# A change to a kernel

A Trainium2 kernel in raw Bass. Each change is traced through the code before it is run; then its result is given, and at the end why.

## The inputs

The reference program's inputs, by name, type and shape:

~~~text
x: float32 [4, 256, 256]
ctx_512: float32 [4, 64, 64]
g_xattn: float32 [4]
g_ffn: float32 [4]
L0_xattn_Wq: float32 [2048, 256]
L0_xattn_w_kc_q: float32 [16, 128, 192]
L0_xattn_w_kc_kv: float32 [16, 128, 64]
L0_xattn_W_qr: float32 [16, 192, 64]
L0_xattn_W_kr: float32 [16, 64, 64]
L0_xattn_Wo: float32 [256, 2048]
L0_ffn_gate_w: float32 [16, 256]
L0_ffn_gate_b: float32 [16]
L0_ffn_w1: float32 [16, 176, 256]
L0_ffn_b1: float32 [16, 176]
L0_ffn_w2: float32 [16, 256, 176]
L0_ffn_b2: float32 [16, 256]
L0_ffn_w3: float32 [16, 176, 256]
L0_ffn_b3: float32 [16, 176]
L0_ffn_ws1: float32 [352, 256]
L0_ffn_bs1: float32 [352]
L0_ffn_ws2: float32 [256, 352]
L0_ffn_bs2: float32 [256]
L0_ffn_ws3: float32 [352, 256]
L0_ffn_bs3: float32 [352]
L1_xattn_Wq: float32 [2048, 256]
L1_xattn_w_kc_q: float32 [16, 128, 192]
L1_xattn_w_kc_kv: float32 [16, 128, 64]
L1_xattn_W_qr: float32 [16, 192, 64]
L1_xattn_W_kr: float32 [16, 64, 64]
L1_xattn_Wo: float32 [256, 2048]
L1_ffn_w1: float32 [1024, 256]
L1_ffn_b1: float32 [1024]
L1_ffn_w2: float32 [256, 1024]
L1_ffn_b2: float32 [256]
L2_xattn_Wq: float32 [256, 256]
L2_xattn_Wkv_expand: float32 [512, 64]
L2_xattn_Wout: float32 [256, 256]
L2_ffn_weight: float32 [256, 256]
L2_ffn_bias: float32 [256]
L3_xattn_Wq: float32 [256, 256]
L3_xattn_Wkv_expand: float32 [512, 64]
L3_xattn_Wout: float32 [256, 256]
L3_ffn_gate_w: float32 [256, 8]
L3_ffn_w_gate_up: float32 [8, 256, 1024]
L3_ffn_w_down: float32 [8, 512, 256]
L3_ffn_shared_gate_up: float32 [256, 1024]
L3_ffn_shared_down: float32 [512, 256]
~~~

## The kernel

This version passes the check below. Parts that the changes do not touch are left out, as marked.

~~~python
from contextlib import ExitStack
import numpy as np
import concourse.bass as bass
from concourse import mybir
P = 128
F32 = mybir.dt.float32
F32R = mybir.dt.float32r
BF16 = mybir.dt.bfloat16
ALU = mybir.AluOpType
ACT = mybir.ActivationFunctionType
AX = mybir.AxisListType.X
B, S, D = 4, 256, 256
L, DC = 64, 64
T = B * S // P
TB = S // P
KD = D // P
H = 16
NP = H // 2
HALF = B * S // 2
MAGIC = 12582912.0
MASKED = -2.0 ** 127
ROT, CQ, R, K = 96, 192, 64, 128
# ... lines 23 to 33 left out
        self.sem, self.n, self.grow = sem, 0, None
# ... lines 35 to 38 left out
    def wait(self, eng, n=None):
# ... lines 40 to 47 left out
def mm3(pe, out, a, b, first=True, last=True):
    pe.matmul(out, a[0], b[0], start=first, stop=False)
    pe.matmul(out, a[0], b[1], start=False, stop=False)
    return pe.matmul(out, a[1], b[0], start=False, stop=last)
def program(nc, A, out):
    with ExitStack() as top:
        phase = [""]
        def sbuf(ctx, name, shape, dt=F32):
            return ctx.enter_context(nc.sbuf_tensor(phase[0] + name, shape, dt))
        def split(ctx, name, shape):
            return sbuf(ctx, name + "_hi", shape, F32R), sbuf(ctx, name + "_lo", shape, F32R)
        def psum(ctx, name, shape, dt=F32):
            return ctx.enter_context(nc.psum_tensor(phase[0] + name, shape, dt))
        used = []
        def sem(ctx, name):
            used.append(nc.alloc_semaphore(phase[0] + name))
            return used[-1]
# ... lines 65 to 68 left out
        X = sbuf(top, "X", [P, T, D])
        XN = sbuf(top, "XN", [P, T, D])
        XT = split(top, "XT", [P, KD, B * S])
        IDENT = sbuf(top, "IDENT", [P, P])
        IDENTB = sbuf(top, "IDENTB", [P, P], BF16)
        ONES = sbuf(top, "ONES", [P, P])
        EPS = sbuf(top, "EPS", [P, 1])
        GATE = sbuf(top, "GATE", [P, 8])
# ... lines 77 to 82 left out
        MASK = sbuf(top, "CAUSAL", [P, L], BF16)
        xt = (XT[0], XT[1])
        def measure(dve, stats, t):
            dve.bn_stats(STATS[:, t, :], X[:, t, :]).then_inc(stats, 1)
            dve.wait_ge(stats, t + 1)
            dve.bn_aggr(MOM[:, t, :], STATS[:, t, :])
# ... lines 89 to 104 left out
                def _(sp):
                    for dst, src in ((graw, "gates"), (IDENT, "ident"), (kvt, "kvT"), (kvs, "kvT_swapped"), (kcos, "kcos"), (ksin, "ksin")):
                        sp.dma_start(dst[:, :], A[src]).then_inc(loaded, 16)
                    sp.dma_start(X[:, :, :], A["x"].rearrange("(t p) d -> p t d", p=P)).then_inc(x_loaded, 16)
                    sp.wait_ge(x_loaded, 16)
                @block.scalar
                def _(act):
                    act.wait_ge(loaded, 96)
                    act.activation(GATE[:, :], graw[:, :], ACT.Tanh).then_inc(gates_done, 1)
                @block.gpsimd
                def _(pool):
                    pool.memset(EPS[:, :], 1e-5)
                    pool.memset(ONES[:, :], 1.0)
                    pool.memset(maskf[:, :], 0.0).then_inc(mask_steps, 1)
                    pool.wait_ge(mask_steps, 1)
                    pool.affine_select(out=maskf[:, :], in_=maskf[:, :], compare_op=ALU.is_ge, fill=MASKED, base=0, pattern=[[-1, L]], channel_multiplier=1).then_inc(mask_steps, 1)
# ... lines 121 to 187 left out
        def latent_rope(Y, AT):
            o_qr, o_kr, o_ck, o_wo, width = pair_columns(0)
            with ExitStack() as ctx:
# ... lines 191 to 202 left out
                def wide(ap):
                    return ap.rearrange("p (n l) -> p n l", l=L)
                QB = psum(ctx, "QB", [P, 4, 512])
# ... lines 206 to 222 left out
                scored = sem(ctx, "scored")
                scores_out, scores_turned = sem(ctx, "scores_out"), sem(ctx, "scores_turned")
                smax = sem(ctx, "row_max")
                shifted = sem(ctx, "shifted")
                expd = sem(ctx, "exponentials")
                ssum = sem(ctx, "row_sums")
                normed = sem(ctx, "probabilities")
                turned = sem(ctx, "turned")
# ... lines 231 to 255 left out
                    def _(sp):
                        sp.dma_start(W[:, :], A["L0_pairs"][0]).then_inc(w_in, 16)
                        sp.dma_start(COS[:, :, :], A["qcos"]).then_inc(tables, 16)
                        sp.dma_start(SIN[:, :, :], A["qsin"]).then_inc(tables, 16)
                        with sp.Fori(1, NP) as p:
                            sp.wait_ge(w_lo[2], p)
                            sp.dma_start(W[:, :], A["L0_pairs"][bass.ds(p, 1), :, :].rearrange("a p n -> (a p) n")).then_inc(w_in, 16)
# ... lines 263 to 268 left out
                        def add(p, u):
                            pool.wait_ge(rope_mul, 8 * p + 2 * (u + 1))
                            pool.tensor_tensor(RP[:, u % 2, 0, :], RP[:, u % 2, 0, :], RP[:, u % 2, 3, :], ALU.add).then_inc(rope_add, 1)
                            pool.tensor_tensor(RP[:, u % 2, 1, :], RP[:, u % 2, 1, :], RP[:, u % 2, 2, :], ALU.add).then_inc(rope_add, 1)
# ... lines 273 to 316 left out
                        def scores(p, half, first=False):
                            act.wait_ge(scored, 4 * p + 3 + half)
                            if not first:
                                act.wait_ge(turned, p)
                            act.activation(PROB[:, half * HALF:(half + 1) * HALF], ST[:, half, :], ACT.Copy).then_inc(scores_out, 1)
# ... lines 322 to 391 left out
                        def sums(p):
                            dve.wait_ge(expd, p + 1)
                            dve.tensor_reduce(SM[:, 1, :], wide(DIFF), AX, ALU.add).then_inc(ssum, 1)
                            dve.wait_ge(ssum, 2 * p + 1)
                            dve.reciprocal(SM[:, 2, :], SM[:, 1, :]).then_inc(ssum, 1)
# ... lines 397 to 487 left out
                        def turn(p):
                            pe.wait_ge(normed, p + 1)
                            for t in range(T):
                                last = pe.transpose(TR[:, t // 4, (t % 4) * P:(t % 4 + 1) * P], PROB[:, t * P:(t + 1) * P], IDENT[:, :])
                            last.then_inc(turned, 1)
# ... lines 493 to 526 left out
                out_ps, added, stats = sem(ctx, "out_in_psum"), sem(ctx, "added"), sem(ctx, "measured")
# ... lines 528 to 555 left out
                    def _(act):
                        for n in range(B * ROUNDS):
                            b, r = divmod(n, ROUNDS)
                            act.wait_ge(z_ps, n + 1)
                            if b >= 2:
                                act.wait_ge(out_ps, TB * (b - 1))
                            act.activation(Z[0][:, b % 2, 2 * r * D:2 * (r + 1) * D], ZP[:, n % 4, :], ACT.Copy).then_inc(z_hi, 1)
# ... lines 563 to 580 left out
        def experts(tag, gate, NE, NC, E, TOP, biased):
# ... lines 582 to 585 left out
            with ExitStack() as ctx:
# ... lines 587 to 604 left out
                DN = psum(ctx, "DN", [P, 4, 512])
# ... lines 606 to 625 left out
                ct_turned, ct_hi, ct_lo = (sem(ctx, f"{tag}_ct_{s}") for s in ("turned", "hi", "lo"))
# ... lines 627 to 634 left out
                with nc.Block() as block:
# ... lines 636 to 723 left out
                    def _(dve):
# ... lines 725 to 796 left out
                        def add(e, half, final=False):
# ... lines 798 to 851 left out
                    def _(pe):
# ... lines 853 to 855 left out
                        for half in range(2):
                            at = slice(half * HALF, (half + 1) * HALF)
# ... lines 858 to 860 left out
                        def up(e, k, first):
# ... lines 862 to 866 left out
                            for mat, bank in ((0, G), (1, U)):
                                for c in range(KD):
                                    at = slice((2 * c + mat) * P, (2 * c + mat + 1) * P)
# ... lines 870 to 923 left out
        def latent_chain(GS, Y, W):
            o_qr, o_kr, o_ck, o_wo, width = pair_columns(1)
            with ExitStack() as ctx:
# ... lines 927 to 930 left out
                PB = psum(ctx, "PB", [P, 4, 512])
                NB = psum(ctx, "NB", [P, 4, 512])
                nrm = norm(ctx, "a1", [NB[:, j, :] for j in range(4)])
# ... lines 934 to 936 left out
                w_hi, w_lo = sem(ctx, "w_hi"), sem(ctx, "w_lo")
                in_ps, part_hi, part_lo = sem(ctx, "in_psum"), sem(ctx, "part_hi"), sem(ctx, "part_lo")
                STEPS = 2 + 2 + 4 + 2 + 4
# ... lines 940 to 952 left out
                with nc.Block() as block:
                    @block.sync
                    def _(sp):
                        for g in range(ROUNDS):
                            for c, cols in enumerate(SECTIONS):
                                if g > 0:
                                    sp.wait_ge(w_lo, NS * (g - 1) + c + 1)
                                sp.dma_start(W[:, :, cols], A["L1_pairs"][2 * g:2 * g + 2, :, cols].rearrange("a p n -> p a n")).then_inc(w_in[c], 16)
                    @block.gpsimd
                    def _(pool):
                        with pool.Fori(0, ROUNDS) as g:
                            for c, cols in enumerate(SECTIONS):
                                pool.wait_ge(w_hi, NS * g + c + 1)
                                pool.tensor_tensor(WS[1][:, :, cols], W[:, :, cols], WS[0][:, :, cols].bitcast(F32), ALU.subtract).then_inc(w_lo, 1)
                    @block.scalar
                    def _(act):
# ... lines 969 to 972 left out
                        def step(g, last=False):
                            for s in range(STEPS):
                                rows, n, dst = place(s, g)
# ... lines 976 to 990 left out
                    def _(dve):
                        nrm["vector"](dve)
                        nrm["vector_low"](dve)
                        with dve.Fori(0, ROUNDS) as g:
                            for s in range(STEPS):
                                rows, n, dst = place(s, g)
# ... lines 997 to 999 left out
                                else:
                                    src = PB[:, s % 4, :].rearrange("p (k b l) -> p k b l", k=KD, b=B)
                                    dve.tensor_tensor(g_parts(s, g, 1), src, g_parts(s, g, 0).bitcast(F32), ALU.subtract).then_inc(part_lo, 1)
                    @block.tensor
                    def _(pe):
# ... lines 1005 to 1007 left out
                        def step(g, first=False):
                            def free(s, need=None):
                                n = (s - 4 if s >= 4 else (s - 2 if s < 2 else s - 6)) if need is None else max(need, s - 4)
                                if not (first and n < 0):
                                    pe.wait_ge(part_lo, STEPS * g + n + 1)
                            pe.wait_ge(w_lo, NS * g + 1)
# ... lines 1014 to 1023 left out
                            pe.wait_ge(w_lo, NS * g + 2)
# ... lines 1025 to 1030 left out
                            pe.wait_ge(w_lo, NS * g + 3)
# ... lines 1032 to 1038 left out
                                last.then_inc(in_ps, 1)
                            pe.wait_ge(w_lo, NS * g + 4)
                            for s in range(10, 14):
                                h = s - 10
                                free(s, need=8 + h // 2)
                                for k in range(KD):
                                    last = mm3(pe, PB[:, s % 4, k * 256:(k + 1) * 256], w(h // 2, O_WQ + D * (h % 2) + P * k, P), (VV[0][:, h, :], VV[1][:, h, :]))
                                last.then_inc(in_ps, 1)
# ... lines 1047 to 1144 stand in the diff
                DIFF = XN[:, :, :].rearrange("p t d -> p (t d)").rearrange("p (a n) -> p a n", a=2)
                PROB = sbuf(ctx, "PROB", [P, 2, H * L])
                AT = split(ctx, "ATT", [P, 2, NP * P])
                SM = sbuf(ctx, "SM", [P, 2, 3, H])
                SC = psum(ctx, "SC", [P, 2, 512])
                TR = psum(ctx, "TR", [P, 2, 512])
                ZP = psum(ctx, "ZP", [P, 2, 512])
                OP = psum(ctx, "OP", [P, 2, 512])
                scored = sem(ctx, f"{tag}_scored")
                smax, shifted, expd, ssum, normed = (sem(ctx, f"{tag}_{s}") for s in ("row_max", "shifted", "exponentials", "row_sums", "probabilities"))
                turned, at_hi, at_lo = (sem(ctx, f"{tag}_{s}") for s in ("turned", "at_hi", "at_lo"))
                z_ps, z_hi, z_lo = (sem(ctx, f"{tag}_{s}") for s in ("z_in_psum", "z_hi", "z_lo"))
                out_ps, added = sem(ctx, f"{tag}_out_in_psum"), sem(ctx, f"{tag}_added")
                stats = sem(ctx, f"{tag}_stats")
# ... lines 1159 to 1162 left out
                def wide(ap):
                    return ap.rearrange("p (h l) -> p h l", l=L)
                def flat(bank):
                    return bank[:, :, :].rearrange("p a n -> p (a n)")
                with nc.Block() as block:
                    if ahead:
                        @block.sync
                        def _(sp):
                            fetch_ahead(sp, ahead, fetched)
                    @block.tensor
                    def _(pe):
                        def score(t):
                            b = t // TB
                            if t >= 1:
                                pe.wait_ge(shifted, t)
# ... lines 1178 to 1183 left out
                            last.then_inc(scored, 1)
# ... lines 1185 to 1192 left out
                        def turn(t):
# ... lines 1194 to 1239 left out
                    def _(pool):
                        for t in range(T):
                            pool.wait_ge(ssum, 2 * t + 2)
                            if t >= 2:
                                pool.wait_ge(turned, t - 1)
                            pool.tensor_tensor(wide(PROB[:, t % 2, :]), wide(DIFF[:, t % 2, :]), SM[:, t % 2, 2, :].unsqueeze(2).broadcast_to((P, H, L)), ALU.mult).then_inc(normed, 1)
                    @block.vector
                    def _(dve):
                        def z_low(n):
                            b, r = divmod(n, ROUNDS)
                            at = slice(2 * r * D, 2 * (r + 1) * D)
                            dve.wait_ge(z_hi, n + 1)
                            dve.tensor_tensor(Z[1][:, b % 2, at], ZP[:, n % 2, :], Z[0][:, b % 2, at].bitcast(F32), ALU.subtract).then_inc(z_lo, 1)
                        def shift(t):
                            dve.wait_ge(scored, t + 1)
                            src = wide(flat(SC))
                            if t >= 2:
                                dve.wait_ge(normed, t - 1)
                            dve.tensor_reduce(SM[:, t % 2, 0, :], src, AX, ALU.max).then_inc(smax, 1)
                            dve.wait_ge(smax, t + 1)
                            dve.tensor_tensor(wide(DIFF[:, t % 2, :]), src, SM[:, t % 2, 0, :].unsqueeze(2).broadcast_to((P, H, L)), ALU.subtract).then_inc(shifted, 1)
                        def sums(t):
                            dve.wait_ge(expd, t + 1)
                            dve.tensor_reduce(SM[:, t % 2, 1, :], wide(DIFF[:, t % 2, :]), AX, ALU.add).then_inc(ssum, 1)
                            dve.wait_ge(ssum, 2 * t + 1)
                            dve.reciprocal(SM[:, t % 2, 2, :], SM[:, t % 2, 1, :]).then_inc(ssum, 1)
                        def add(t):
                            dve.wait_ge(out_ps, t + 1)
                            dve.scalar_tensor_tensor(out=X[:, t, :], in0=OP[:, t % 2, 0:D], scalar=GATE[:, gate:gate + 1], in1=X[:, t, :],
                                                     op0=ALU.mult, op1=ALU.add).then_inc(added, 1)
                            dve.wait_ge(added, t + 1)
                            measure(dve, stats, t)
                        for i in range(T + 2):
                            if i >= 3:
                                add(i - 3)
                            if i < T:
                                shift(i)
                                z_low(2 * i)
                                sums(i)
                            if 1 <= i <= T:
                                at = (i - 1) % 2
                                dve.wait_ge(at_hi, i)
                                dve.tensor_tensor(AT[1][:, at, :], flat(TR), AT[0][:, at, :].bitcast(F32), ALU.subtract).then_inc(at_lo, 1)
# ... lines 1283 to 1288 stand in the diff
                LE = sbuf(ctx, "LE", [P, 2048])
                WQT = sbuf(ctx, "WQT", [P, 2, 2048], F32R)
                ASUM = sbuf(ctx, "ASUM", [P, 2])
                THR = sbuf(ctx, "THR", [P, 2, 2])
                B1 = sbuf(ctx, "B1", [P, NF])
                B2 = sbuf(ctx, "B2", [P, D])
                B2G = sbuf(ctx, "B2G", [P, D])
                HF = sbuf(ctx, "HF", [P, 2, HALF])
                HS = split(ctx, "HS", [P, NF, B * S])
                UP = psum(ctx, "UP", [P, 4, 512])
                NB = psum(ctx, "NB", [P, 4, 512])
                nrm = norm(ctx, "f1", [NB[:, j, :] for j in range(4)])
# ... lines 1301 to 1306 left out
                down_done, added, stats = sem(ctx, "down_done"), sem(ctx, "added"), sem(ctx, "measured")
                CHUNKS = [(half, f) for half in range(2) for f in range(NF)]
                with nc.Block() as block:
                    @block.sync
                    def _(sp):
                        sp.dma_start(B1[:, :], A["f1_b1"]).then_inc(b_in, 16)
                        sp.dma_start(B2[:, :], A["f1_b2"]).then_inc(b_in, 16)
                        fetch_ahead(sp, ahead, fetched)
                    @block.gpsimd
                    def _(pool):
                        pool.wait_ge(b2_ready, 1)
                        pool.wait_ge(nrm["xn_ready"], T)
                        pool.tensor_tensor(X[:, :, :], X[:, :, :], B2G[:, :].unsqueeze(1).broadcast_to((P, T, D)), ALU.add).then_inc(b2_added, 1)
                    @block.vector
                    def _(dve):
                        for i in range(2):
                            dve.tensor_reduce(ASUM[:, i:i + 1], WT[:, i, :], AX, ALU.add, apply_absolute_value=True).then_inc(sums_ready, 1)
# ... lines 1324 to 1338 left out
                        def parts(n):
                            half, f = CHUNKS[n]
                            at = slice(half * HALF, (half + 1) * HALF)
# ... lines 1342 to 1345 left out
                        def add(t):
# ... lines 1347 to 1391 left out
        def int8(gate, ahead):
            with ExitStack() as ctx:
                WF = sbuf(ctx, "WF", [P, KD, D])
                WR = sbuf(ctx, "WR", [P, KD, D])
                WQ = sbuf(ctx, "WQ8", [P, KD, D], BF16)
# ... lines 1397 to 1413 left out
                OP = psum(ctx, "OP", [P, 4, 512])
                nrm = norm(ctx, "f2", None)
# ... lines 1416 to 1420 left out
                out_ps, added = sem(ctx, "out_in_psum"), sem(ctx, "added")
                bias_ready, bias_added = sem(ctx, "bias_ready"), sem(ctx, "bias_added")
                ysteps, stats = sem(ctx, "scaled"), sem(ctx, "measured")
# ... lines 1424 to 1429 left out
                with nc.Block() as block:
                    @block.sync
                    def _(sp):
                        sp.dma_start(WF[:, :, :], A["f2_w"].rearrange("(k p) d -> p k d", p=P)).then_inc(loaded, 16)
                        sp.dma_start(BI[:, :], A["f2_bias"]).then_inc(loaded, 16)
                        fetch_ahead(sp, ahead, fetched)
# ... lines 1436 to 1445 left out
                    def _(act):
                        nrm["deviation"](act)
                        for h in range(2):
                            act.wait_ge(xt_ps, h + 1)
                            act.activation(XQT[:, :, h * HALF:(h + 1) * HALF], TP[:, h, :].rearrange("p (k n) -> p k n", k=KD), ACT.Copy).then_inc(xt_sb, 1)
                        act.wait_ge(wt_ps, 1)
                        act.activation(WQT[:, :, :].rearrange("p k o -> p (k o)"), WP[:, :], ACT.Copy).then_inc(wt_ready, 1)
                    @block.vector
                    def _(dve):
# ... lines 1455 to 1491 left out
                        for t in range(T):
                            dve.wait_ge(out_ps, t + 1)
                            if t >= 4:
                                dve.wait_ge(added, t - 3)
                            dve.scalar_tensor_tensor(out=YS[:, t % 4, :], in0=OP[:, t % 4, 0:D], scalar=XM[:, 1, t:t + 1], in1=WSB[:, :],
                                                     op0=ALU.mult, op1=ALU.mult).then_inc(ysteps, 1)
                            if t >= 2:
                                dve.wait_ge(added, t - 1)
                                measure(dve, stats, t - 2)
                        for t in (T - 2, T - 1):
                            dve.wait_ge(added, t + 1)
                            measure(dve, stats, t)
                    @block.tensor
                    def _(pe):
# ... lines 1506 to 1524 left out
                        for t in range(T):
# ... lines 1526 to 1530 left out
                            last.then_inc(out_ps, 1)
        with ExitStack() as ctx:
            phase[0] = "attn0_"
            Y = split(ctx, "Y", [P, NP * D])
            AT = split(ctx, "AT", [P, NP * B * S])
            latent_rope(Y, AT)
            phase[0] = "attn0_out_"
            latent_out(Y, AT, 0)
# ... lines 1539 to 1545 stand in the diff
                width = pair_columns(1)[-1]
                STAGE = sbuf(layer1, "STAGE", [P, 2 * width])
                WT = STAGE[:, 0:2 * 2048].rearrange("p (i n) -> p i n", i=2)
                with ExitStack() as ctx:
                    phase[0] = "chain1_"
                    GS = split(ctx, "GS", [P, KD, B, H * L])
                    Y = split(ctx, "Y", [P, NP * D])
                    latent_chain(GS, Y, STAGE[:, :].rearrange("p (a n) -> p a n", a=2))
                    def latent_values(b, pair):
                        at = slice(pair * D, (pair + 1) * D)
                        return (KVB[0][:, b, :], KVB[1][:, b, :]), (Y[0][:, at], Y[1][:, at])
                    phase[0] = "attn1_"
                    attend("a1", GS, latent_values, 1, 1.0, False, [(WT, A["f1_w"])])
                phase[0] = "ffn1_"
# ... lines 1560 to 1576 stand in the diff
                    clear_semaphores()
        phase[0] = "ffn3_"
        experts("f3", 7, 9, 4, 8, 2, False)
        phase[0] = ""
        with ExitStack() as ctx:
            stored = sem(ctx, "stored")
            with nc.Block() as block:
                @block.sync
                def _(sp):
                    sp.dma_start(out.rearrange("(t p) d -> p t d", p=P), X[:, :, :]).then_inc(stored, 16)
                    sp.wait_ge(stored, 16)
# ... lines 1588 to 1590 left out
    return np.repeat(np.sin(f), 2, axis=-1).astype(np.float32), np.repeat(np.cos(f), 2, axis=-1).astype(np.float32)
def constants():
# ... lines 1593 to 1595 left out
    c = {
        "ident": np.eye(P, dtype=np.float32),
        "kcos": np.tile(cos.T, (2, B)), "ksin": np.tile(sin.T, (2, B)),
# ... lines 1599 to 1633 left out
        for chunk, tile, to, rows in ((2 * j, 3 * j, 0, slice(0, P)), (1, 1 + j, 64 * j, slice(P, hid))):
# ... lines 1635 to 1640 left out
def layout(i):
# ... lines 1642 to 1645 left out
    ctxT = i["ctx_512"].reshape(B * L, DC).T
# ... lines 1647 to 1650 left out
        a[f"L{l}_pairs"] = pairs(l, *(i[f"L{l}_xattn_{n}"] for n in ("Wq", "w_kc_q", "w_kc_kv", "W_qr", "W_kr", "Wo")))
    f0 = {k[7:]: v for k, v in i.items() if k.startswith("L0_ffn_")}
    a["f0_up"], a["f0_down"], a["f0_bias"] = expert_pairs(f0)
    a["f0_router"] = f0["gate_w"].T.reshape(KD, P, 16).transpose(1, 0, 2)
    a["f0_router_bias"] = np.broadcast_to(f0["gate_b"][None], (P, 16))
    a["f0_b2"] = np.concatenate([f0["b2"], f0["bs2"][None]])
    w1, w2 = i["L1_ffn_w1"], i["L1_ffn_w2"]
    a["f1_w"] = np.stack([w1.T.reshape(KD, P, 1024).transpose(1, 0, 2).reshape(P, 2048), w2.T.reshape(8, P, D).transpose(1, 0, 2).reshape(P, 2048)], 1)
# ... lines 1659 to 1666 stand in the diff
    gu = gu.reshape(9, KD, P, 2, 4, P)
    a["f3_up"] = gu.transpose(0, 2, 4, 1, 3, 5).reshape(9, P, -1)
    dn = np.concatenate([i["L3_ffn_w_down"], i["L3_ffn_shared_down"][None]])
    a["f3_down"] = dn.reshape(9, 4, P, D).transpose(0, 2, 1, 3).reshape(9, P, -1)
    a["f3_router"] = i["L3_ffn_gate_w"].reshape(KD, P, 8).transpose(1, 0, 2)
    return {k: np.ascontiguousarray(v) for k, v in a.items()}
def kernel(**inputs):
    import concourse.bacc as bacc
# ... lines 1675 to 1682 left out
~~~

## The check

Each version is built for the chip and then run in the instruction-level simulator with its race detector on. The run must end, and the outputs must be finite and agree with the reference within bounds. A version can fail by a data race, a semaphore race, a deadlock, NaN or inf, wrong values, a read of memory that it has not written, or a refusal by the build. The simulator fills memory that was never written with NaN and refuses most reads of bytes that still belong to an earlier tile. The race detector takes semaphore waits and drains, with what follows from them, as order. Queue order serves between TensorE's matmuls and transposes, except in the row-tile case below; on another engine it does not order a compute instruction's write after an earlier compute instruction's read, whatever the distance. It also counts as data races, when nothing orders them, two engines on one PSUM bank and 32-partition quadrant, reads included; two matmuls from different row tiles of one tiling mode into one bank and quadrant; and two Pool instructions in which different Q7 cores both read or both write the same 16 partitions, the cores being counted from each operand's start partition. A wait on an engine's compute instruction covers its earlier compute instructions. Most reads of SBUF or PSUM bytes last written under another tensor's name are refused, padding included.

## Change 1, to the kernel above

~~~diff
--- before.py
+++ after.py
@@ -1047,98 +1047,6 @@
                         step(0, True)
                         with pe.Fori(1, ROUNDS) as g:
                             step(g)
-        def plain_chain(tag, GS, VB, WO, CW, QO, MASK):
-            with ExitStack() as ctx:
-                CWS = split(ctx, "CWS", [DC, B * L + 2 * D])
-                WQ = split(ctx, "WQ", [P, 2, D])
-                KVF = sbuf(ctx, "KVF", [P, 4, B * L])
-                KVH = sbuf(ctx, "KVH", [P, 4, B * L], F32R)
-                KVL = sbuf(ctx, "KVL", [P, 4, B * L], F32R)
-                KB = split(ctx, "KB", [P, 2, 512])
-                PB = psum(ctx, "PB", [P, 4, 512])
-                NB = psum(ctx, "NB", [P, 4, 512])
-                nrm = norm(ctx, tag, [NB[:, j, :] for j in range(4)])
-                w_hi, w_lo = sem(ctx, f"{tag}_w_hi"), sem(ctx, f"{tag}_w_lo")
-                kv_ps, kv_hi, kv_lo = (sem(ctx, f"{tag}_kv_{s}") for s in ("in_psum", "hi", "lo"))
-                kb_hi, kb_lo = sem(ctx, f"{tag}_kb_hi"), sem(ctx, f"{tag}_kb_lo")
-                vb_hi, vb_lo = sem(ctx, f"{tag}_vb_hi"), sem(ctx, f"{tag}_vb_lo")
-                g_ps, g_hi, g_lo = (sem(ctx, f"{tag}_g_{s}") for s in ("in_psum", "hi", "lo"))
-                UNITS = [(b, j) for b in range(B) for j in range(2)]
-                def spread(dst, src):
-                    return (dst.rearrange("p (h l) -> p h l", h=8), src.bitcast(F32).unsqueeze(1).broadcast_to((P, 8, L)),
-                            MASK[:, :].unsqueeze(2).broadcast_to((P, 8, L)), ALU.mult)
-                with nc.Block() as block:
-                    @block.tensor
-                    def _(pe):
-                        pe.wait_ge(w_lo, 1)
-                        for j in range(2):
-                            for q in range(2):
-                                c = B * L + j * D + q * P
-                                last = mm3(pe, PB[:, j, q * 256:(q + 1) * 256], (CWS[0][:, c:c + P], CWS[1][:, c:c + P]), (CWS[0][:, 0:B * L], CWS[1][:, 0:B * L]))
-                            last.then_inc(kv_ps, 1)
-                        nrm["tensor"](pe)
-                        pe.wait_ge(w_lo, 3)
-                        for u, (b, j) in enumerate(UNITS):
-                            pe.wait_ge(kb_hi, u + 1)
-                            pe.wait_ge(kb_lo, u + 1)
-                            for k in range(KD):
-                                n = 2 * u + k
-                                if n >= 4:
-                                    pe.wait_ge(g_lo, n - 3)
-                                elif n < 2:
-                                    pe.wait_ge(kv_lo, 2)
-                                mm3(pe, PB[:, n % 4, :], (WQ[0][:, j, k * P:(k + 1) * P], WQ[1][:, j, k * P:(k + 1) * P]),
-                                    (KB[0][:, u % 2, :], KB[1][:, u % 2, :])).then_inc(g_ps, 1)
-                    @block.scalar
-                    def _(act):
-                        nrm["deviation"](act)
-                        act.activation(CWS[0][:, :], CW[:, :], ACT.Copy).then_inc(w_hi, 1)
-                        act.activation(WQ[0][:, :, :], QO[:, 0:2, :], ACT.Copy).then_inc(w_hi, 1)
-                        act.activation(WO[0][:, :, :], QO[:, 2:4, :], ACT.Copy).then_inc(w_hi, 1)
-                        for j in range(2):
-                            act.wait_ge(kv_ps, j + 1)
-                            act.activation(KVH[:, 2 * j:2 * j + 2, :].rearrange("p q n -> p (q n)"), PB[:, j, :], ACT.Copy).then_inc(kv_hi, 1)
-                        nrm["scalar"](act)
-                        for n in range(2 * len(UNITS)):
-                            (b, j), k = UNITS[n // 2], n % 2
-                            act.wait_ge(g_ps, n + 1)
-                            act.activation(GS[0][:, k, b, j * 512:(j + 1) * 512], PB[:, n % 4, :], ACT.Copy).then_inc(g_hi, 1)
-                    @block.gpsimd
-                    def _(pool):
-                        for n, (dst, src, full) in enumerate(((CWS[1][:, :], CWS[0][:, :], CW[:, :]), (WQ[1][:, :, :], WQ[0][:, :, :], QO[:, 0:2, :]),
-                                                              (WO[1][:, :, :], WO[0][:, :, :], QO[:, 2:4, :]))):
-                            pool.wait_ge(w_hi, n + 1)
-                            pool.tensor_tensor(dst, full, src.bitcast(F32), ALU.subtract).then_inc(w_lo, 1)
-                        pool.wait_ge(kv_lo, 2)
-                        for u, (b, j) in enumerate(UNITS):
-                            if u >= 2:
-                                pool.wait_ge(g_ps, 2 * (u - 1))
-                            pool.tensor_tensor(*spread(KB[1][:, u % 2, :], KVL[:, j, b * L:(b + 1) * L])).then_inc(kb_lo, 1)
-                        for u, (b, j) in enumerate(UNITS):
-                            pool.tensor_tensor(*spread(VB[1][:, j, b, :], KVL[:, 2 + j, b * L:(b + 1) * L])).then_inc(vb_lo, 1)
-                    @block.vector
-                    def _(dve):
-                        nrm["vector"](dve)
-                        for j in range(2):
-                            dve.wait_ge(kv_hi, j + 1)
-                            at = KVL[:, 2 * j:2 * j + 2, :].rearrange("p q n -> p (q n)")
-                            dve.tensor_tensor(at, PB[:, j, :], KVH[:, 2 * j:2 * j + 2, :].bitcast(F32).rearrange("p q n -> p (q n)"), ALU.subtract).then_inc(kv_lo, 1)
-                        def keys(u):
-                            b, j = UNITS[u]
-                            if u >= 2:
-                                dve.wait_ge(g_ps, 2 * (u - 1))
-                            dve.tensor_tensor(*spread(KB[0][:, u % 2, :], KVH[:, j, b * L:(b + 1) * L])).then_inc(kb_hi, 1)
-                        keys(0)
-                        keys(1)
-                        nrm["vector_low"](dve)
-                        for u, (b, j) in enumerate(UNITS):
-                            for n in (2 * u, 2 * u + 1):
-                                dve.wait_ge(g_hi, n + 1)
-                                at = slice(j * 512, (j + 1) * 512)
-                                dve.tensor_tensor(GS[1][:, n % 2, b, at], PB[:, n % 4, :], GS[0][:, n % 2, b, at].bitcast(F32), ALU.subtract).then_inc(g_lo, 1)
-                            if u + 2 < len(UNITS):
-                                keys(u + 2)
-                            dve.tensor_tensor(*spread(VB[0][:, j, b, :], KVH[:, 2 + j, b * L:(b + 1) * L])).then_inc(vb_hi, 1)
         def attend(tag, GS, values, gate, scale, causal, ahead=()):
             with ExitStack() as ctx:
                 Z = split(ctx, "Z", [P, 2, NP * D])
@@ -1283,6 +1191,219 @@
                             if i < T:
                                 z_low(2 * i + 1)
                         add(T - 1)
+        def plain_attend(tag, gate, CW, QO, MASKH):
+            with ExitStack() as ctx:
+                CWS = split(ctx, "CWS", [DC, 2 * B * L + 2 * D])
+                WQ = split(ctx, "WQ", [P, 2, D])
+                KH = sbuf(ctx, "KH", [P, 2 * B * L], F32R)
+                KL = sbuf(ctx, "KL", [P, 2 * B * L], F32R)
+                KB = split(ctx, "KB", [P, B, 2, 512])
+                VP = sbuf(ctx, "VP", [P, B, 2, 640])
+                QT = split(ctx, "QT", [P, 2, B * S])
+                E = sbuf(ctx, "E", [P, 4, H * L])
+                AT = sbuf(ctx, "AT", [P, 2, NP, S])
+                CTS = sbuf(ctx, "CTS", [P, 2, 2, S])
+                SM = sbuf(ctx, "SM", [P, 2, 3, H])
+                SC = psum(ctx, "SC", [P, 4, 512])
+                TR = psum(ctx, "TR", [P, 2, 512])
+                CT = psum(ctx, "CT", [P, 512])
+                OP = psum(ctx, "OP", [P, 512])
+                nrm = norm(ctx, tag, [SC[:, j, :] for j in range(4)])
+                w_hi, w_lo = sem(ctx, f"{tag}_w_hi"), sem(ctx, f"{tag}_w_lo")
+                kv_ps, k_hi, k_lo, v_out = (sem(ctx, f"{tag}_{s}") for s in ("kv_in_psum", "k_hi", "k_lo", "v_out"))
+                v_clear = sem(ctx, f"{tag}_v_clear")
+                kb_hi, kb_lo = sem(ctx, f"{tag}_kb_hi"), sem(ctx, f"{tag}_kb_lo")
+                q_ps, q_hi, q_lo = (sem(ctx, f"{tag}_q_{s}") for s in ("in_psum", "hi", "lo"))
+                scored = sem(ctx, f"{tag}_scored")
+                smax, shifted, expd, ssum, normed = (sem(ctx, f"{tag}_{s}") for s in ("row_max", "shifted", "exponentials", "row_sums", "probabilities"))
+                turned, at_out = sem(ctx, f"{tag}_turned"), sem(ctx, f"{tag}_at_out")
+                ctx_ps, ct_out = sem(ctx, f"{tag}_context_in_psum"), sem(ctx, f"{tag}_context_out")
+                out_ps, added, stats = (sem(ctx, f"{tag}_{s}") for s in ("out_in_psum", "added", "measured"))
+                QBANK = (TR[:, 0, :], TR[:, 1, :], CT[:, :], OP[:, :])
+                VBANK = (TR[:, 1, :], CT[:, :])
+                STEPS = T + 5
+                def wide(ap):
+                    return ap.rearrange("p (h l) -> p h l", l=L)
+                def scores(t):
+                    return SC[:, 2 * (t % 2):2 * (t % 2) + 2, :].rearrange("p a n -> p (a n)")
+                def spread(dst, src):
+                    return (dst.rearrange("p (h l) -> p h l", h=8), src.bitcast(F32).unsqueeze(1).broadcast_to((P, 8, L)),
+                            MASKH[:, :].unsqueeze(2).broadcast_to((P, 8, L)), ALU.mult)
+                def keys_at(b, j):
+                    return slice(j * B * L + b * L, j * B * L + (b + 1) * L)
+                with nc.Block() as block:
+                    @block.tensor
+                    def _(pe):
+                        pe.wait_ge(w_lo, 1)
+                        latent = [part[:, 0:2 * B * L].rearrange("p (b a l) -> p b a l", b=B, a=2)[:, :, 0, :] for part in CWS]
+                        for j in range(2):
+                            c = 2 * B * L + j * P
+                            last = mm3(pe, TR[:, 0, j * B * L:(j + 1) * B * L].rearrange("p (b l) -> p b l", b=B), (CWS[0][:, c:c + P], CWS[1][:, c:c + P]), latent)
+                        last.then_inc(kv_ps, 1)
+                        for b in range(B):
+                            twice = [part[:, 2 * b * L:2 * (b + 1) * L] for part in CWS]
+                            c = 2 * B * L + D
+                            last = mm3(pe, VBANK[b // 2][:, (b % 2) * D:(b % 2 + 1) * D], twice, (CWS[0][:, c:c + D], CWS[1][:, c:c + D]))
+                            if b % 2 == 1:
+                                last.then_inc(kv_ps, 1)
+                        nrm["tensor"](pe)
+                        pe.wait_ge(w_lo, 2)
+                        for u in range(4):
+                            half, j = divmod(u, 2)
+                            pe.wait_ge(nrm["ready"], 2 * (half + 1))
+                            if u == 0:
+                                pe.wait_ge(k_lo, 1)
+                            elif u < 3:
+                                pe.wait_ge(v_out, 4 * u)
+                            for k in range(KD):
+                                last = mm3(pe, QBANK[u], (WQ[0][:, k, j * P:(j + 1) * P], WQ[1][:, k, j * P:(j + 1) * P]),
+                                           (xt[0][:, k, half * HALF:(half + 1) * HALF], xt[1][:, k, half * HALF:(half + 1) * HALF]), first=k == 0, last=k == KD - 1)
+                            last.then_inc(q_ps, 1)
+                        def score(t):
+                            b, masked = t // TB, t % TB == 0
+                            pe.wait_ge(q_lo, 2 * (t // 4 + 1))
+                            pe.wait_ge(kb_hi, 2 * (b + 1))
+                            pe.wait_ge(kb_lo, 2 * (b + 1))
+                            if t >= 2:
+                                pe.wait_ge(shifted, t - 1)
+                            for j in range(2):
+                                dst = SC[:, 2 * (t % 2) + j, :]
+                                if masked:
+                                    pe.matmul(dst.rearrange("p (h l) -> p h l", l=L), IDENTB[:, :], MASK[:, :].unsqueeze(1).broadcast_to((P, 8, L)), start=True, stop=False)
+                                last = mm3(pe, dst, (QT[0][:, j, t * P:(t + 1) * P], QT[1][:, j, t * P:(t + 1) * P]),
+                                           (KB[0][:, b, j, :], KB[1][:, b, j, :]), first=not masked)
+                            last.then_inc(scored, 1)
+                        def turn(t):
+                            pe.wait_ge(normed, t + 1)
+                            if t >= 1:
+                                pe.wait_ge(at_out, t)
+                            for pair in range(NP):
+                                last = pe.transpose(TR[:, pair // 4, (pair % 4) * P:(pair % 4 + 1) * P], E[:, t % 4, pair * P:(pair + 1) * P], IDENT[:, :])
+                            last.then_inc(turned, 1)
+                        def context(b):
+                            pe.wait_ge(at_out, TB * (b + 1))
+                            if b == 0:
+                                pe.wait_ge(v_out, 2 * B)
+                            else:
+                                pe.wait_ge(ct_out, b)
+                            for j in range(2):
+                                for q in range(4):
+                                    last = pe.matmul(CT[:, j * S:(j + 1) * S], VP[:, b, j, q * P:(q + 1) * P], AT[:, b % 2, 4 * j + q, :], start=q == 0, stop=q == 3)
+                            last.then_inc(ctx_ps, 1)
+                        def project(b):
+                            pe.wait_ge(ct_out, b + 1)
+                            for t in range(TB * b, TB * (b + 1)):
+                                if t >= 2:
+                                    pe.wait_ge(added, t - 1)
+                                for j in range(2):
+                                    last = pe.matmul(OP[:, (t % 2) * D:(t % 2 + 1) * D], CTS[:, b % 2, j, (t % 2) * P:(t % 2 + 1) * P], QO[:, 2 + j, :], start=j == 0, stop=j == 1)
+                                last.then_inc(out_ps, 1)
+                        for i in range(STEPS):
+                            if i < T:
+                                score(i)
+                            if i >= 4 and i % 2 == 0 and (i - 4) // 2 < B:
+                                context((i - 4) // 2)
+                            if 2 <= i < T + 2:
+                                turn(i - 2)
+                            if i >= 5 and i % 2 == 1 and (i - 5) // 2 < B:
+                                project((i - 5) // 2)
+                    @block.scalar
+                    def _(act):
+                        nrm["deviation"](act)
+                        act.activation(CWS[0][:, :], CW[:, :], ACT.Copy).then_inc(w_hi, 1)
+                        act.activation(WQ[0][:, :, :], QO[:, 0:2, :], ACT.Copy).then_inc(w_hi, 1)
+                        act.wait_ge(kv_ps, 1)
+                        act.activation(KH[:, :], TR[:, 0, :], ACT.Copy).then_inc(k_hi, 1)
+                        act.wait_ge(v_clear, 1)
+                        for n in range(2):
+                            act.wait_ge(kv_ps, n + 2)
+                            for b in (2 * n, 2 * n + 1):
+                                for a in range(2):
+                                    rows = slice(64 * a, 64 * a + 64)
+                                    src = VBANK[n][rows, (b % 2) * D:(b % 2 + 1) * D].rearrange("p (j q a c) -> p j q a c", j=2, q=4, a=2)[:, :, :, a, :]
+                                    dst = VP[rows, b, :, :].rearrange("p j (q r) -> p j q r", q=4)[:, :, :, a * 16:(a + 1) * 16]
+                                    act.activation(dst, src, ACT.Copy).then_inc(v_out, 1)
+                        nrm["scalar"](act)
+                        for u in range(4):
+                            half, j = divmod(u, 2)
+                            act.wait_ge(q_ps, u + 1)
+                            act.activation(QT[0][:, j, half * HALF:(half + 1) * HALF], QBANK[u], ACT.Copy).then_inc(q_hi, 1)
+                        for i in range(STEPS):
+                            if i >= 4 and i % 2 == 0 and (i - 4) // 2 < B:
+                                b = (i - 4) // 2
+                                act.wait_ge(ctx_ps, b + 1)
+                                if b >= 2:
+                                    act.wait_ge(out_ps, TB * (b - 1))
+                                act.activation(CTS[:, b % 2, :, :].rearrange("p j n -> p (j n)"), CT[:, :], ACT.Copy).then_inc(ct_out, 1)
+                            if 2 <= i < T + 2:
+                                t = i - 2
+                                act.wait_ge(turned, t + 1)
+                                if t // TB >= 2:
+                                    act.wait_ge(ctx_ps, t // TB - 1)
+                                act.activation(AT[:, t // TB % 2, :, (t % TB) * P:(t % TB + 1) * P], TR[:, :, :].rearrange("p a (q n) -> p (a q) n", q=4), ACT.Copy).then_inc(at_out, 1)
+                            if i < T:
+                                act.wait_ge(shifted, i + 1)
+                                act.activation(E[:, i % 4, :], E[:, i % 4, :], ACT.Exp, scale=0.25).then_inc(expd, 1)
+                    @block.gpsimd
+                    def _(pool):
+                        pool.wait_ge(w_hi, 1)
+                        pool.tensor_tensor(CWS[1][:, :], CW[:, :], CWS[0][:, :].bitcast(F32), ALU.subtract).then_inc(w_lo, 1)
+                        pool.memset(VP[:, :, :, :].rearrange("p b j n -> p (b j n)"), 0.0).then_inc(v_clear, 1)
+                        pool.wait_ge(w_hi, 2)
+                        pool.tensor_tensor(WQ[1][:, :, :], QO[:, 0:2, :], WQ[0][:, :, :].bitcast(F32), ALU.subtract).then_inc(w_lo, 1)
+                        pool.wait_ge(k_lo, 1)
+                        for b in range(B):
+                            for j in range(2):
+                                pool.tensor_tensor(*spread(KB[1][:, b, j, :], KL[:, keys_at(b, j)])).then_inc(kb_lo, 1)
+                        for t in range(T):
+                            pool.wait_ge(ssum, 2 * t + 2)
+                            pool.tensor_tensor(wide(E[:, t % 4, :]), wide(E[:, t % 4, :]), SM[:, t % 2, 2, :].unsqueeze(2).broadcast_to((P, H, L)), ALU.mult).then_inc(normed, 1)
+                    @block.vector
+                    def _(dve):
+                        nrm["vector"](dve)
+                        dve.wait_ge(k_hi, 1)
+                        dve.tensor_tensor(KL[:, :], TR[:, 0, :], KH[:, :].bitcast(F32), ALU.subtract).then_inc(k_lo, 1)
+                        dve.wait_ge(k_lo, 1)
+                        def keys(b):
+                            for j in range(2):
+                                dve.tensor_tensor(*spread(KB[0][:, b, j, :], KH[:, keys_at(b, j)])).then_inc(kb_hi, 1)
+                        keys(0)
+                        nrm["vector_low"](dve)
+                        for u in range(4):
+                            half, j = divmod(u, 2)
+                            at = slice(half * HALF, (half + 1) * HALF)
+                            dve.wait_ge(q_hi, u + 1)
+                            dve.tensor_tensor(QT[1][:, j, at], QBANK[u], QT[0][:, j, at].bitcast(F32), ALU.subtract).then_inc(q_lo, 1)
+                        def shift(t):
+                            dve.wait_ge(scored, t + 1)
+                            if t >= 2:
+                                dve.wait_ge(normed, t - 1)
+                            if t >= 4:
+                                dve.wait_ge(turned, t - 3)
+                            dve.tensor_reduce(SM[:, t % 2, 0, :], wide(scores(t)), AX, ALU.max).then_inc(smax, 1)
+                            dve.wait_ge(smax, t + 1)
+                            dve.tensor_tensor(wide(E[:, t % 4, :]), wide(scores(t)), SM[:, t % 2, 0, :].unsqueeze(2).broadcast_to((P, H, L)), ALU.subtract).then_inc(shifted, 1)
+                        def sums(t):
+                            dve.wait_ge(expd, t + 1)
+                            dve.tensor_reduce(SM[:, t % 2, 1, :], wide(E[:, t % 4, :]), AX, ALU.add).then_inc(ssum, 1)
+                            dve.wait_ge(ssum, 2 * t + 1)
+                            dve.reciprocal(SM[:, t % 2, 2, :], SM[:, t % 2, 1, :]).then_inc(ssum, 1)
+                        def add(t):
+                            dve.wait_ge(out_ps, t + 1)
+                            dve.scalar_tensor_tensor(out=X[:, t, :], in0=OP[:, (t % 2) * D:(t % 2 + 1) * D], scalar=GATE[:, gate:gate + 1], in1=X[:, t, :],
+                                                     op0=ALU.mult, op1=ALU.add).then_inc(added, 1)
+                            dve.wait_ge(added, t + 1)
+                            measure(dve, stats, t)
+                        for i in range(STEPS):
+                            if 1 <= i <= T:
+                                sums(i - 1)
+                            if i < T:
+                                shift(i)
+                            if i % 2 == 0 and i // 2 + 1 < B:
+                                keys(i // 2 + 1)
+                            if i >= 6 and i % 2 == 0:
+                                add(i - 6)
+                                add(i - 5)
         def ternary(gate, WT, ahead):
             NF = 8
             with ExitStack() as ctx:
@@ -1539,7 +1660,7 @@
         phase[0] = "ffn0_"
         experts("f0", 4, 9, 3, 16, 6, True)
         with ExitStack() as mid:
-            CW = sbuf(mid, "CW", [DC, B * L + 2 * D])
+            CW = sbuf(mid, "CW", [DC, 2 * B * L + 2 * D])
             QO = sbuf(mid, "QO", [P, 4, D])
             HM = sbuf(mid, "HEADMASK", [P, 8])
             with ExitStack() as layer1:
@@ -1560,17 +1681,8 @@
                 ternary(5, WT, [(CW[:, :], A["a2_cw"]), (HM[:, :], A["headmask"]), (QO[:, :, :], A["a2_qo"])])
             clear_semaphores()
             for layer in (2, 3):
-                with ExitStack() as ctx:
-                    phase[0] = f"chain{layer}_"
-                    GS = split(ctx, "GS", [P, KD, B, H * L])
-                    VB = split(ctx, "VB", [P, 2, B, 512])
-                    WO = split(ctx, "WO", [P, 2, D])
-                    plain_chain(f"a{layer}", GS, VB, WO, CW, QO, HM)
-                    def values(b, pair):
-                        j, c = pair // 4, (pair % 4) * P
-                        return (VB[0][:, j, b, c:c + P], VB[1][:, j, b, c:c + P]), (WO[0][:, j, :], WO[1][:, j, :])
-                    phase[0] = f"attn{layer}_"
-                    attend(f"b{layer}", GS, values, layer, 0.25, True)
+                phase[0] = f"attn{layer}_"
+                plain_attend(f"a{layer}", layer, CW, QO, HM)
                 if layer == 2:
                     phase[0] = "ffn2_"
                     int8(6, [(CW[:, :], A["a3_cw"]), (QO[:, :, :], A["a3_qo"])])
@@ -1659,8 +1771,9 @@
     a["f1_b1"] = i["L1_ffn_b1"].reshape(8, P).T
     a["f1_b2"] = np.broadcast_to(i["L1_ffn_b2"][None], (P, D))
     for l in (2, 3):
-        a[f"a{l}_cw"] = np.concatenate([ctxT, i[f"L{l}_xattn_Wkv_expand"].T], axis=1)
-        a[f"a{l}_qo"] = np.concatenate([i[f"L{l}_xattn_Wq"].reshape(2, P, D), i[f"L{l}_xattn_Wout"].T.reshape(2, P, D)]).transpose(1, 0, 2)
+        twice = np.repeat(ctxT.reshape(DC, B, 1, L), 2, 2).reshape(DC, -1)
+        a[f"a{l}_cw"] = np.concatenate([twice, i[f"L{l}_xattn_Wkv_expand"].T], axis=1)
+        a[f"a{l}_qo"] = np.concatenate([i[f"L{l}_xattn_Wq"].T.reshape(2, P, D), i[f"L{l}_xattn_Wout"].T.reshape(2, P, D)]).transpose(1, 0, 2)
     a["f2_w"] = i["L2_ffn_weight"]
     a["f2_bias"] = np.broadcast_to(i["L2_ffn_bias"][None], (P, D))
     gu = np.concatenate([i["L3_ffn_w_gate_up"], i["L3_ffn_shared_gate_up"][None]])
~~~

### Trace

1. Hunks in order.
   - Hunk 1 removes `plain_chain` with its semaphores.
   - Hunk 2 adds `plain_attend`. Its PSUM is `SC` (4 banks), `TR` (2), `CT` (1) and `OP` (1). Its SBUF is `CWS`, `WQ`, `KH`, `KL`, `KB`, `VP`, `QT`, `E`, `AT`, `CTS` and `SM`, with a new semaphore family.
   - Hunk 3 widens `CW` from 768 to 1024 columns.
   - Hunk 4 replaces the chain and attend pair in layers 2 and 3 by `plain_attend`.
   - Hunk 5 lays out `a{l}_cw` with each context repeated twice, and `a{l}_qo` with `Wq` transposed.

2. Space. 4+2+1+1 = 8 banks, exactly the PSUM. The new SBUF per partition is 8 (`CWS`) + 4 + 2 + 2 + 32 (`KB`) + 20 (`VP`) + 16 (`QT`) + 16 (`E`) + 16 (`AT`) + 4 KiB, about 120 KiB. The printed long-lived buffers add about 42 KiB. The removed phase already had a 64 KiB `GS`. `CW` grows by 1 KiB. No space refusal follows from the printed lines.

3. Layout of values. Does each 128-column window of `VP` hold the right channels? `(q r)` gives r = 160, so head pair q is written at 160q + 16a. `context` reads `q * P:(q + 1) * P`, which puts it at offset 32q + 16a in the window. Windows 0..3 hold columns 0-31, 160-191, 320-351 and 480-511, one block each. With `AT` rows 64a + l, four matmuls give channels j·128 + 32q + 16a + c. The rest is zero from the Pool memset, and ACT waits `v_clear` before it writes. The values are correct.

4. Projections. `CW` holds 512 context columns, then key weights, then value weights at `2 * B * L + D`. `twice` has M = 128, rows (a, l). `latent` picks copy 0 for 4×64 = 256 columns. `WQ` is (input chunk, row, output), so `WQ[0][:, k, j * P:...]` against `xt` yields queries transposed. The scores contract 128 channels with the masked `KB`. `QO[:, 2 + j, :]` matches `CTS` chunk j. Shapes agree.

5. Early bank reuse. Query unit 0 takes `TR[:, 0]` after `k_lo` 1, and that DVE read itself followed `k_hi`. Unit 1 takes `TR[:, 1]` after `v_out` 4, which is the four copies of batches 0 and 1. Unit 2 takes `CT` after `v_out` 8. Unit 3 takes `OP`, unused until then. `score(0)` writes `SC` after `q_lo` 2, issued behind `nrm["vector_low"]`. `turn(0)` follows that same wait, which covers both `TR` banks. `score(4)` waits `q_lo` 4 before `context(0)` touches `CT` and before `project(0)` touches `OP`. These close.

6. Rings. `score(t)` reuses its banks after `shifted` t-1, that is `shift(t-2)`. `shift(t)` overwrites `E[:, t % 4]` after `turned` t-3, that is `turn(t-4)`. `normed` t-1 covers all `SM` readers of t-2. `AT` for batch b waits `ctx_ps` b-1. `CTS` for b ≥ 2 waits `out_ps` 2(b-1). `CT` is rewritten after `ct_out` b. `TR` is rewritten after `at_out` t. All reuse distances hold.

7. Deadlock? `project(1)` at PE i=7 needs `added` 2 for t=3. DVE runs `add(0)` and `add(1)` at i=6, after `shift(6)`, which needs `scored` 7 from PE i=6. They also need `out_ps` 2 from PE i=5. At the end, `project(3)` at i=11 needs `added` 6, from DVE i=10. `add(7)` at i=12 needs `out_ps` 8. Every wait has an earlier producer.

8. `OP` is one bank: `OP[:, (t % 2) * D:(t % 2 + 1) * D]` puts even and odd tiles in halves of the same 2 KiB. In the removed phase's `attend`, `OP` was `[P, 2, 512]`, a bank per parity. Can DVE read one half while TensorE writes the other? First trip: `project(0)` increments `out_ps` after t=0 and goes on to t=1 unhindered, while `add(0)` waits only `out_ps` 1. But DVE first passes `shift(6)`, which waits `scored` 7. `score(6)` is issued at PE i=6, after all of `project(0)` at i=5, and a wait on it covers the earlier matmuls. This trip is ordered.

9. Other direction, `project(1)` at PE i=7. For t=2 it runs `pe.wait_ge(added, t - 1)`, so `added` ≥ 1, which is `add(0)` only. It then writes `OP[:, 0:256]` on all 128 partitions. DVE at i=6, after `add(0)`, runs `measure(0)`, then `add(1)`, which reads `OP[:, 256:512]` in the same bank. Does any other PE wait cover `add(1)`?
   - `score(7)` waits `shifted` 6, from `shift(5)` at DVE i=5.
   - `turn(5)` waits `normed` 6, hence `sums(5)`, first in DVE i=6 and ahead of both adds. Its `at_out` 5 is ACT work on tile 4.
   - `project(1)` waits `ct_out` 2. ACT makes that copy at its i=6, after `exp(5)`, which needs `shifted` 6.
   - The `added` wait for t=3 comes after the writes of t=2.
   
   Nothing orders `add(1)`'s read with t=2's matmuls.

10. Consequence. The Trainium skill's PSUM page says TensorE writing and VectorE reading one bank × quadrant collide even at disjoint columns, and that guarding must be by bank. The same gap recurs at `project(2)` with t=4 (`added` ≥ 3 leaves `add(3)` open) and at `project(3)` with t=6 (`added` ≥ 5 leaves `add(5)` open). The data in the halves is otherwise safe, since a `start` clears only bits and the other half's group is finished.

11. Legality. The context and output matmuls use F32 on both sides. Pool touches only SBUF. The mask matmul is BF16 on both sides. ACT copies at partitions 64-127 start both operands at 64. `nrm["ready"]` is defined in left-out lines.

12. Forecast. The arithmetic, space and waits elsewhere hold. The fault expected first is the unordered bank access between DVE `add(2b-1)` and TensorE `project(b)` at t = 2b, first at b=1 in layer 2. It is missing from the wait graph on every schedule, so the race detector should report it.

Verdict before the run: it fails with a data race (chance of passing: 5 in 100).

### Result

The version failed with a data race.

~~~text
PsumBankConflict: PSUM bank conflict (core 0): DVE READ(attn2_OP) and the earlier PE WRITE(attn2_OP) both use PSUM bank 7, partitions 0-31, and nothing orders them: the earlier instruction is PE instruction #4309 and engine DVE is only synchronized with PE instructions through #4277.
Prior Instruction I-5753 :  PE Matmult out=[dt.float32@attn2_OP_set:[[512, 128], [1, 256]]] in=[dt.float32@ffn0_QO_set+768:[[1024, 128], [1, 256]], dt.float32@attn2_CTS_set+768:[[1024, 128], [1, 128]]] start_tensor_calc=False stop_tensor_calc=True tile_size=(128, 128) tile_position=(0, 0)  update:S[attn2_a2_out_in_psum]++1
Current Instruction I-6034 : DVE TensorScalarPtr wait:S[attn2_a2_out_in_psum]>=2 out=[dt.float32@X_set+256:[[2048, 128], [1, 256]]] in=[dt.float32@attn2_OP_set+256:[[512, 128], [1, 256]], dt.float32@GATE_set+2:[[8, 128], [1, 1]], dt.float32@X_set+256:[[2048, 128], [1, 256]]] op0=AluOpType.mult reverse0=False op1=AluOpType.add reverse1=False apply_transpose=False is_tensor_scalar_addr=False is_scalar_tensor_tensor=True is_tensor_tensor_scan=False negate_second_output=False  update:S[attn2_a2_added]++1
~~~

## Trying a fix

Step 9 found it: I-5753 is tile 2's closing matmul in `project(1)`, I-6034 is `add(1)`. The same slip opposite: `add(2)` awaits only `out_ps` 3 while tile 3 writes the bank; `scored` 8 precedes `project(1)`. `add(4)` and `add(6)` likewise. Without spare banks, order whole batches.

~~~diff
--- before.py
+++ after.py
@@ -1295,5 +1295,5 @@
                             for t in range(TB * b, TB * (b + 1)):
                                 if t >= 2:
-                                    pe.wait_ge(added, t - 1)
+                                    pe.wait_ge(added, TB * b)
                                 for j in range(2):
                                     last = pe.matmul(OP[:, (t % 2) * D:(t % 2 + 1) * D], CTS[:, b % 2, j, (t % 2) * P:(t % 2 + 1) * P], QO[:, 2 + j, :], start=j == 0, stop=j == 1)
@@ -1390,5 +1390,5 @@
                             dve.reciprocal(SM[:, t % 2, 2, :], SM[:, t % 2, 1, :]).then_inc(ssum, 1)
                         def add(t):
-                            dve.wait_ge(out_ps, t + 1)
+                            dve.wait_ge(out_ps, TB * (t // TB + 1))
                             dve.scalar_tensor_tensor(out=X[:, t, :], in0=OP[:, (t % 2) * D:(t % 2 + 1) * D], scalar=GATE[:, gate:gate + 1], in1=X[:, t, :],
                                                      op0=ALU.mult, op1=ALU.add).then_inc(added, 1)
~~~

PE now enters batch b only after `added` 2b, and DVE reads `OP` only after both tiles of its batch, so neither engine meets the other in that bank. The new risk is a deadlock: `project(b)` at PE i=2b+5 needs the adds of DVE i=2b+4, which need `project(b-1)` at PE i=2b+3, so no cycle forms. Later faults in layer 3 or wrong values remain possible, but none shows in the printed lines. Chance of passing: 85 in 100.

The patched version passed the check.

The check passes, so the detector finds no unordered access to `OP`; neither hunk ran alone, and the patched version was not run on a chip. It cures the fault: it takes away the overlap of adds with the other tile's matmuls in the same bank, which is the race itself. Waiting for `added` t before each tile instead would deadlock at t=1: `add(0)` follows `shift(6)`, which needs `score(6)`. "DVE reads `OP` only after both tiles" is false: `QBANK[3]` is `OP`, read in the query step; `score(4)`'s wait for `q_lo` 4 orders that read before `project(0)`.

## Why change 1 failed

The rule is the one on the Trainium skill's PSUM page, and the detector's: two engines may not use one bank and quadrant unordered, even at disjoint columns. In the removed pair, `OP` of `attend` was `[P, 2, 512]`, so neighbouring tiles lay in different banks. A run on a chip would be harmed if the accesses overlap: the page measures an error notification and wrong read data.

The trace in hindsight. Step 9 decided it, and step 8's ordering of the first trip through `scored` 7 holds.

Step 12 is false in "waits elsewhere hold". The reverse race, `add(2)` against the matmuls of t=3, is open too: DVE's latest other PE order is `turned` 6, which ACT waited for before the `expd` 8 of `sums(7)`, and `turn(5)` is issued before `project(1)`. That race was not run separately. The patched version orders it through `out_ps`, and the recurrences of step 10 through `added`. Step 11 noted that `nrm["ready"]` is left out, and nothing rested on it.

To carry over. When two tiles are packed into the halves of one PSUM bank, check both directions by bank and quadrant: waits, there or earlier, must order every access by one engine before or after every access by the other, whichever halves they touch.
